# Four pre-normalised graph layers over dense adjacency: attention, GAT, GRU, multi-head GAT

A Trainium2 kernel in Tile, and a series of changes to it. Each change is traced through the code, then its result is given.

Each pair of graphs is a Python generator that issues four residual layers in steps marked by `yield`; a loop at the end takes one step of each pair in `active` in turn, oldest first, with up to three pairs under way and a lead of seven steps. TensorE does the products and transposes into four two-bank `ps` buffers; VectorE, ScalarE and GpSimd do masks, softmax, normalisation and gates, with results in SBUF. Weights stay in `const`, and the first step of pair p issues the loads of `x` and `adj` for pair p + 1 into the `io` pool. Tile places all semaphores; the order between pairs comes from slots, since the tiles of one tag are first written in code order and a slot passes on only after its last reader.

## The inputs

The reference program's inputs, by name, type and shape:

~~~text
x: float32 [64, 256, 256]
adj: int32 [64, 256, 256]
L0_gnn_Wq: float32 [256, 256]
L0_gnn_Wk: float32 [256, 256]
L0_gnn_Wv: float32 [256, 256]
L0_gnn_Wo: float32 [256, 256]
L0_gnn_bo: float32 [256]
L1_gnn_W: float32 [256, 256]
L1_gnn_a: float32 [512, 1]
L2_gnn_weight: float32 [3, 256, 256]
L2_gnn_w_ih: float32 [768, 256]
L2_gnn_w_hh: float32 [768, 256]
L2_gnn_b_ih: float32 [768]
L2_gnn_b_hh: float32 [768]
L3_gnn_W: float32 [256, 256]
L3_gnn_b: float32 [256]
L3_gnn_a: float32 [4, 128]
~~~

## The kernel

This version passes the check below.

~~~python
import math
from contextlib import ExitStack
import concourse.bass as bass
import concourse.tile as tile
from concourse import mybir
from concourse.masks import make_identity
from concourse._compat import with_exitstack
FP = mybir.dt.float32
I32 = mybir.dt.int32
AF = mybir.ActivationFunctionType
ALU = mybir.AluOpType
AX = mybir.AxisListType
P = 128
EPS = 1e-5
BIG = 3.0e38
FILL0 = -1.0e9
FILL = -9.0e15
ALPHA = 0.2
@with_exitstack
def tile_adj_preln_d4(
    ctx: ExitStack,
    tc: tile.TileContext,
    x: bass.AP,
    adj: bass.AP,
    wq: bass.AP,
    wk: bass.AP,
    wv: bass.AP,
    wo: bass.AP,
    bo: bass.AP,
    w1: bass.AP,
    a1: bass.AP,
    ggw: bass.AP,
    w_ih: bass.AP,
    w_hh: bass.AP,
    b_ih: bass.AP,
    b_hh: bass.AP,
    w3: bass.AP,
    b3: bass.AP,
    a3: bass.AP,
    out: bass.AP,
):
    nc = tc.nc
    B, N, D = x.shape
    NL = ggw.shape[0]
    H0, H3 = 8, a3.shape[0]
    D0, C3 = D // H0, D // H3
    assert N == 2 * P and D == 2 * P and B % 2 == 0 and H0 == 8 and H3 == 4
    T = 4
    N2 = 2 * N
    SCALE = 1.0 / math.sqrt(D0)
    const = ctx.enter_context(tc.tile_pool(name="const", bufs=1))
    io = ctx.enter_context(tc.tile_pool(name="io", bufs=3))
    psum = ctx.enter_context(tc.tile_pool(name="psum", bufs=4, space=bass.MemoryType.PSUM))
    def bank2(name):
        return psum.tile([P, 2, 512], FP, tag="ps", name=name)
    def flat(ap):
        return ap.rearrange("p a b -> p (a b)")
    mm = nc.tensor.matmul
    def loads(p):
        xt = io.tile([P, T, D], FP, tag="x", name=f"x_{p}")
        at = io.tile([P, T, N], I32, tag="adj", name=f"adj_{p}")
        nc.sync.dma_start(xt, x[2 * p : 2 * p + 2].rearrange("g (c p) d -> p (g c) d", p=P))
        nc.sync.dma_start(at, adj[2 * p : 2 * p + 2].rearrange("g (c p) d -> p (g c) d", p=P))
        return xt, at
    loaded = {0: loads(0)}
    ident = const.tile([P, P], FP, name="ident")
    make_identity(nc, ident)
    mhalf = const.tile([P, T], FP, name="mhalf")
    nc.vector.memset(mhalf, -0.5)
    def load_w(name, w):
        t = const.tile([P, w.shape[0] // P, w.shape[1]], FP, name=name)
        nc.sync.dma_start(t, w.rearrange("(k p) o -> p k o", p=P))
        return t
    wq_sb = load_w("wq_sb", wq)
    wk_sb = load_w("wk_sb", wk)
    wv_sb = load_w("wv_sb", wv)
    wo_sb = load_w("wo_sb", wo)
    gg_sb = const.tile([P, NL, 2, D], FP, name="gg_sb")
    for l in range(NL):
        nc.sync.dma_start(gg_sb[:, l], ggw[l].rearrange("(k p) o -> p k o", p=P))
    def row_bcast(dst, vec):
        n = vec.shape[0]
        nc.sync.dma_start(
            dst, bass.AP(tensor=vec.tensor, offset=vec.offset, ap=[[0, P], [1, n]])
        )
    bo_bc = const.tile([P, D], FP, name="bo_bc")
    row_bcast(bo_bc, bo)
    w1a = const.tile([P, 2, D + 1], FP, name="w1a")
    nc.sync.dma_start(w1a[:, :, 0:D], w1.rearrange("(k p) o -> p k o", p=P))
    wa1_bc = const.tile([P, 2, P], FP, name="wa1_bc")
    w3a = const.tile([P, 2, D + H3], FP, name="w3a")
    wdst_bc = const.tile([P, 2, H3, P], FP, name="wdst_bc")
    b3a_bc = const.tile([P, D + H3], FP, name="b3a_bc")
    row_bcast(b3a_bc[:, 0:D], b3)
    wihT = const.tile([P, 2, 3 * D], FP, name="wihT")
    whhT = const.tile([P, 2, 3 * D], FP, name="whhT")
    brz = const.tile([P, 4], FP, name="brz")
    bih_sb = const.tile([P, 6], FP, name="bih_sb")
    bhh_sb = const.tile([P, 6], FP, name="bhh_sb")
    nc.sync.dma_start(bih_sb, b_ih.rearrange("(k p) -> p k", p=P))
    nc.sync.dma_start(bhh_sb, b_hh.rearrange("(k p) -> p k", p=P))
    with tc.tile_pool(name="prep", bufs=1) as prep:
        def transposed(dst, src, rows):
            n = rows // P
            for k in range(2):
                for o in range(0, n, 4):
                    m = min(4, n - o)
                    ps = bank2(f"tw_{k}_{o}")
                    for i in range(m):
                        nc.tensor.transpose(
                            ps[:, 0, i * P : (i + 1) * P],
                            src[:, o + i, k * P : (k + 1) * P],
                            ident,
                        )
                    nc.vector.tensor_copy(dst[:, k, o * P : (o + m) * P], ps[:, 0, 0 : m * P])
        for w, wT, nm in ((w_ih, wihT, "wih_sb"), (w_hh, whhT, "whh_sb")):
            t = prep.tile([P, 6, D], FP, tag="wg", bufs=2, name=nm)
            nc.sync.dma_start(t, w.rearrange("(k p) d -> p k d", p=P))
            transposed(wT, t, 3 * D)
        nc.vector.tensor_add(brz, bih_sb[:, 0:4], bhh_sb[:, 0:4])
        nc.vector.tensor_scalar_mul(brz, brz, 0.5)
        w1T = prep.tile([P, 2, D], FP, name="w1T")
        transposed(w1T, w1a, D)
        a1_sb = prep.tile([P, 2, 2], FP, name="a1_sb")
        nc.sync.dma_start(a1_sb.rearrange("p w k -> p (w k)"), a1.rearrange("(c p) e -> p (c e)", p=P))
        for f in range(2):
            ps = bank2(f"wa_{f}")
            for k in range(2):
                mm(ps[:, 0, 0:2], w1T[:, k, f * P : (f + 1) * P], a1_sb[:, :, k], start=k == 0, stop=k == 1)
            wa = prep.tile([P, 2], FP, tag="wa", bufs=2, name=f"wa_sb_{f}")
            nc.vector.tensor_copy(wa, ps[:, 0, 0:2])
            nc.vector.tensor_copy(wa1_bc[:, f, :], wa[:, 0:1].to_broadcast([P, P]))
            nc.vector.tensor_copy(w1a[:, f, D : D + 1], wa[:, 1:2])
        w3_sb = prep.tile([P, 2, D], FP, name="w3_sb")
        nc.sync.dma_start(w3_sb, w3.rearrange("(k p) o -> p k o", p=P))
        transposed(w3a, w3_sb, D)
        blk = prep.tile([P, 2, 2, H3], FP, name="blk")
        nc.vector.memset(blk, 0.0)
        for h in range(H3):
            r0 = (h * C3) % P
            for w in range(2):
                nc.sync.dma_start(
                    blk[r0 : r0 + C3, h * C3 // P, w, h : h + 1],
                    a3[h : h + 1, w * C3 : (w + 1) * C3].rearrange("o c -> c o"),
                )
        for f in range(2):
            ps = bank2(f"w3s_{f}")
            for k in range(2):
                mm(
                    ps[:, 0, 0 : 2 * H3],
                    w3_sb[:, k, f * P : (f + 1) * P],
                    blk[:, k].rearrange("p w h -> p (w h)"),
                    start=k == 0,
                    stop=k == 1,
                )
            nc.vector.tensor_copy(w3a[:, f, D : D + H3], ps[:, 0, 0:H3])
            ws = prep.tile([P, H3], FP, tag="ws", bufs=2, name=f"ws_{f}")
            nc.vector.tensor_copy(ws, ps[:, 0, H3 : 2 * H3])
            nc.vector.tensor_copy(wdst_bc[:, f], ws.unsqueeze(2).to_broadcast([P, H3, P]))
        b3_sb = prep.tile([P, 2], FP, name="b3_sb")
        nc.sync.dma_start(b3_sb, b3.rearrange("(k p) -> p k", p=P))
        b3_w = prep.tile([P, 2, P], FP, name="b3_w")
        nc.vector.tensor_copy(b3_w, b3_sb.unsqueeze(2).to_broadcast([P, 2, P]))
        blk_s = prep.tile([P, 2, H3], FP, name="blk_s")
        nc.vector.tensor_add(blk_s, blk[:, :, 0, :], blk[:, :, 1, :])
        ps = bank2("b3s")
        for k in range(2):
            mm(ps[:, 0, 0:H3], b3_w[:, k, :], blk_s[:, k, :], start=k == 0, stop=k == 1)
        nc.vector.tensor_copy(b3a_bc[:, D : D + H3], ps[:, 0, 0:H3])
    work = ctx.enter_context(tc.tile_pool(name="work", bufs=2))
    small = ctx.enter_context(tc.tile_pool(name="small", bufs=4))
    def w4(name):
        return work.tile([P, T, D], FP, tag="w4", bufs=20, name=name)
    def w4T(name):
        return w4(name).rearrange("p (a b) d -> p a (b d)", a=2)
    def w8(name):
        return work.tile([P, H0, N], FP, tag="w8", bufs=4, name=name)
    def mask(name):
        return work.tile([P, T, N], FP, tag="mask", bufs=2, name=name)
    def norm_relu_T(xt, nm):
        st = small.tile([P, T, 6], FP, tag="st", name=f"st_{nm}")
        mv = small.tile([P, T, 2], FP, tag="mv", name=f"mv_{nm}")
        for t in range(T):
            nc.vector.bn_stats(st[:, t, :], xt[:, t, :])
        for t in range(T):
            nc.vector.bn_aggr(mv[:, t, :], st[:, t, :])
        rs = small.tile([P, T], FP, tag="rs", name=f"rs_{nm}")
        nc.gpsimd.tensor_scalar_add(rs, mv[:, :, 1], EPS)
        nc.gpsimd.tensor_tensor(rs, rs, mhalf, ALU.pow)
        xn = w4(f"xn_{nm}")
        for t in range(T):
            nc.vector.tensor_scalar(
                xn[:, t, :], xt[:, t, :], mv[:, t, 0:1], rs[:, t : t + 1], ALU.subtract, ALU.mult
            )
        yield
        ps = bank2(f"psn_{nm}")
        for k in range(2):
            for t in range(T):
                nc.tensor.transpose(ps[:, k, t * P : (t + 1) * P], xn[:, t, k * P : (k + 1) * P], ident)
        hT = work.tile([P, 2, N2], FP, tag="hT", bufs=4, name=f"hT_{nm}")
        nc.scalar.activation(hT, ps, AF.Relu)
        return hT
    def token_mm(rhs, hT, ps4):
        for t in range(T):
            for k in range(2):
                mm(ps4[t], hT[:, k, t * P : (t + 1) * P], rhs[:, k, :], start=k == 0, stop=k == 1)
    def token_ps(name):
        ps = bank2(name)
        v = ps.rearrange("p a (b d) -> p (a b) d", d=D)
        return v, [v[:, t, :] for t in range(T)]
    def exp_rows(e, n, zs, nm):
        mx = small.tile([P, n], FP, tag=f"mx{n}", name=f"mx_{nm}")
        nc.vector.tensor_reduce(mx, e, AX.X, ALU.max, negate=True)
        for i in range(n):
            nc.scalar.activation(
                e[:, i, :], e[:, i, :], AF.Exp, bias=mx[:, i : i + 1], accum_out=zs[:, i : i + 1]
            )
    def layer0(xt, at, p):
        mb0 = mask(f"mb0_{p}")
        nc.vector.tensor_scalar(mb0, at, 0.0, BIG, ALU.is_gt, ALU.mult)
        nc.gpsimd.tensor_scalar_add(mb0, mb0, FILL0)
        hT = yield from norm_relu_T(xt, f"0_{p}")
        nc.gpsimd.tensor_add(xt, xt, bo_bc.unsqueeze(1).to_broadcast([P, T, D]))
        yield
        qk = []
        for w, nm in ((wq_sb, "q"), (wk_sb, "k")):
            ps = bank2(f"ps{nm}_{p}")
            for o in range(2):
                for k in range(2):
                    mm(ps[:, o, :], w[:, k, o * P : (o + 1) * P], hT[:, k, :], start=k == 0, stop=k == 1)
            t = w4T(f"{nm}T_{p}")
            nc.scalar.copy(t, ps)
            qk.append(t)
        qT, kT = qk
        psv, psv4 = token_ps(f"psv_{p}")
        token_mm(wv_sb, hT, psv4)
        v = w4(f"v_{p}")
        nc.vector.tensor_copy(v, psv)
        yield
        ctxs = w4(f"ctxs_{p}")
        def scores(t):
            g = t // 2
            s = w8(f"s_{p}_{t}")
            for half in range(2):
                ps = bank2(f"pss_{p}_{t}_{half}")
                for cc in range(2):
                    for j in range(2):
                        r = (2 * half + j) * D0
                        mm(
                            ps[:, j, cc * N : (cc + 1) * N],
                            qT[r : r + D0, cc, t * P : (t + 1) * P],
                            kT[r : r + D0, cc, g * N : (g + 1) * N],
                            start=True,
                            stop=True,
                        )
                nc.vector.scalar_tensor_tensor(
                    s[:, 4 * half : 4 * half + 4, :],
                    ps.rearrange("p a (b d) -> p (a b) d", d=N),
                    SCALE,
                    mb0[:, t : t + 1, :].to_broadcast([P, 4, N]),
                    ALU.mult,
                    ALU.min,
                )
            zs = small.tile([P, H0], FP, tag="zs8", name=f"zs0_{p}_{t}")
            exp_rows(s, H0, zs, f"0_{p}_{t}")
            return s, zs
        def attend(t, s, zs):
            g = t // 2
            pT = w8(f"pT_{p}_{t}").rearrange("p h (c d) -> p h c d", c=2)
            for half in range(2):
                ps = bank2(f"pst_{p}_{t}_{half}")
                psr = ps.rearrange("p a (b d) -> p (a b) d", d=P)
                for i in range(4):
                    for c in range(2):
                        nc.tensor.transpose(
                            psr[:, 2 * i + c, :], s[:, 4 * half + i, c * P : (c + 1) * P], ident
                        )
                dst = pT[:, 4 * half : 4 * half + 4].rearrange("p h c d -> p (h c d)")
                if half:
                    nc.scalar.copy(dst, flat(ps))
                else:
                    nc.vector.tensor_copy(dst, flat(ps))
            rz = small.tile([P, H0], FP, tag="rz8", name=f"rz0_{p}_{t}")
            nc.vector.reciprocal(rz, zs)
            ps = bank2(f"psc_{p}_{t}")
            for i in range(H0):
                h = 4 * (i % 2) + i // 2
                for c in range(2):
                    mm(
                        ps[:, 0, h * D0 : (h + 1) * D0],
                        pT[:, i, c, :],
                        v[:, 2 * g + c, h * D0 : (h + 1) * D0],
                        start=c == 0,
                        stop=c == 1,
                    )
            nc.vector.tensor_tensor(
                ctxs[:, t, :].rearrange("p (c h d) -> p c h d", c=2, d=D0),
                ps[:, 0, 0:D].rearrange("p (c h d) -> p c h d", c=2, d=D0),
                rz.rearrange("p (h c) -> p c h", c=2).unsqueeze(3).to_broadcast([P, 2, 4, D0]),
                ALU.mult,
            )
        before = None
        for t in range(T):
            now = (t, *scores(t))
            yield
            if before is not None:
                attend(*before)
                yield
            before = now
        attend(*before)
        yield
        ps = bank2(f"psct_{p}")
        for k in range(2):
            for t in range(T):
                nc.tensor.transpose(ps[:, k, t * P : (t + 1) * P], ctxs[:, t, k * P : (k + 1) * P], ident)
        cT = w4T(f"cT_{p}")
        nc.scalar.copy(cT, ps)
        yield
        pso, pso4 = token_ps(f"pso_{p}")
        token_mm(wo_sb, cT, pso4)
        nc.vector.tensor_add(xt, pso, xt)
        yield
    def layer1(xt, at, p):
        m1 = w4(f"m1_{p}")
        nc.vector.tensor_scalar(m1, at, 0.0, None, ALU.is_gt)
        yield
        ps, ps4 = token_ps(f"psm_{p}")
        for g in range(2):
            for cj in range(2):
                for ci in range(2):
                    nc.tensor.transpose(
                        ps4[2 * g + cj][:, ci * P : (ci + 1) * P],
                        m1[:, 2 * g + ci, cj * P : (cj + 1) * P],
                        ident,
                    )
        mb1 = mask(f"mb1_{p}")
        nc.vector.tensor_scalar(mb1, ps, BIG, FILL, ALU.mult, ALU.add)
        hT = yield from norm_relu_T(xt, f"1_{p}")
        yield
        psf = bank2(f"psf_{p}")
        for k in range(2):
            mm(psf[:, 0, :], wa1_bc[:, k, :], hT[:, k, :], start=k == 0, stop=k == 1)
        wh = w4(f"wh_{p}")
        f2 = small.tile([P, T], FP, tag="f2", name=f"f2_{p}")
        for g in range(2):
            ps = bank2(f"psw_{p}_{g}")
            for c in range(2):
                t = 2 * g + c
                for k in range(2):
                    mm(ps[:, c, 0 : D + 1], hT[:, k, t * P : (t + 1) * P], w1a[:, k, :], start=k == 0, stop=k == 1)
            nc.vector.tensor_copy(f2[:, 2 * g : 2 * g + 2].unsqueeze(2), ps[:, :, D : D + 1])
            nc.scalar.copy(wh[:, 2 * g : 2 * g + 2, :], ps[:, :, 0:D])
        e = w4(f"e1_{p}")
        for g in range(2):
            nc.vector.tensor_tensor(
                e[:, 2 * g : 2 * g + 2, :],
                psf[:, 0:1, g * N : (g + 1) * N].to_broadcast([P, 2, N]),
                f2[:, 2 * g : 2 * g + 2].unsqueeze(2).to_broadcast([P, 2, N]),
                ALU.add,
            )
        nc.vector.scalar_tensor_tensor(e, e, ALPHA, e, ALU.mult, ALU.max)
        nc.vector.tensor_tensor(e, e, mb1, ALU.min)
        zs = small.tile([P, T], FP, tag="zs4", name=f"zs1_{p}")
        exp_rows(e, T, zs, f"1_{p}")
        rz = small.tile([P, T], FP, tag="rz4", name=f"rz1_{p}")
        nc.vector.reciprocal(rz, zs)
        nc.vector.tensor_tensor(wh, wh, rz.unsqueeze(2).to_broadcast([P, T, D]), ALU.mult)
        yield
        ps, ps4 = token_ps(f"psh_{p}")
        for t in range(T):
            g, ci = divmod(t, 2)
            for cj in range(2):
                mm(
                    ps4[t],
                    e[:, 2 * g + cj, ci * P : (ci + 1) * P],
                    wh[:, 2 * g + cj, :],
                    start=cj == 0,
                    stop=cj == 1,
                )
        ex = w4(f"ex_{p}")
        nc.vector.tensor_scalar_min(ex, ps, 0.0)
        nc.scalar.activation(ex, ex, AF.Exp)
        nc.vector.scalar_tensor_tensor(ex, ex, -1.0, xt, ALU.add, ALU.add)
        nc.vector.scalar_tensor_tensor(xt, ps, 0.0, ex, ALU.max, ALU.add)
        yield
    def layer2(xt, at, p):
        am = mask(f"am_{p}")
        nc.vector.tensor_scalar(am, at, 0.0, None, ALU.not_equal)
        hT = yield from norm_relu_T(xt, f"2_{p}")
        yield
        for l in range(NL):
            nm = f"{p}_{l}"
            psm, psm4 = token_ps(f"psgm_{nm}")
            token_mm(gg_sb[:, l], hT, psm4)
            m = w4(f"m_{nm}")
            nc.scalar.copy(m, psm)
            yield
            psa = bank2(f"psa_{nm}")
            for o in range(2):
                for g in range(2):
                    for c in range(2):
                        mm(
                            psa[:, o, g * N : (g + 1) * N],
                            m[:, 2 * g + c, o * P : (o + 1) * P],
                            am[:, 2 * g + c, :],
                            start=c == 0,
                            stop=c == 1,
                        )
            aT = w4T(f"aT_{nm}")
            nc.scalar.copy(aT, psa)
            yield
            def gate(terms, o0, name):
                ps = bank2(f"{name}_{nm}")
                for o in range(2):
                    c0 = (o0 + o) * P
                    n = 0
                    for w, src in terms:
                        for k in range(2):
                            mm(
                                ps[:, o, :],
                                w[:, k, c0 : c0 + P],
                                src[:, k, :],
                                start=n == 0,
                                stop=n == 2 * len(terms) - 1,
                            )
                            n += 1
                return ps
            both = ((whhT, hT), (wihT, aT))
            def sigmoid(o0, name):
                ps = gate(both, o0, f"ps{name}")
                s = w4T(f"{name}_{nm}")
                for o in range(2):
                    nc.scalar.activation(
                        s[:, o, :], ps[:, o, :], AF.Tanh, bias=brz[:, o0 + o : o0 + o + 1], scale=0.5
                    )
                nc.vector.tensor_scalar(s, s, 0.5, 0.5, ALU.mult, ALU.add)
                return s
            r = sigmoid(0, "r")
            pshn = gate(((whhT, hT),), 4, "pshn")
            hn = w4T(f"hn_{nm}")
            for o in range(2):
                nc.vector.scalar_tensor_tensor(
                    hn[:, o, :], pshn[:, o, :], bhh_sb[:, 4 + o : 5 + o], r[:, o, :], ALU.add, ALU.mult
                )
            psin = gate(((wihT, aT),), 4, "psin")
            nc.vector.tensor_add(hn, psin, hn)
            for o in range(2):
                nc.scalar.activation(hn[:, o, :], hn[:, o, :], AF.Tanh, bias=bih_sb[:, 4 + o : 5 + o])
            yield
            z = sigmoid(2, "z")
            hnew = work.tile([P, 2, N2], FP, tag="hT", bufs=4, name=f"hg_{nm}")
            nc.gpsimd.tensor_sub(hnew, hT, hn)
            nc.vector.tensor_mul(hnew, hnew, z)
            nc.vector.tensor_add(hnew, hnew, hn)
            hT = hnew
            yield
        ps, ps4 = token_ps(f"psx_{p}")
        for t in range(T):
            for k in range(2):
                nc.tensor.transpose(ps4[t][:, k * P : (k + 1) * P], hT[:, k, t * P : (t + 1) * P], ident)
        nc.vector.tensor_add(xt, ps, xt)
        yield
    def layer3(xt, at, p):
        mb3 = mask(f"mb3_{p}")
        nc.vector.tensor_scalar(mb3, at, 1.0, BIG, ALU.is_equal, ALU.mult)
        nc.gpsimd.tensor_scalar_add(mb3, mb3, FILL)
        hT = yield from norm_relu_T(xt, f"3_{p}")
        yield
        f = work.tile([P, T, D + H3], FP, tag="f3", bufs=1, name=f"f3_{p}")
        for g in range(2):
            ps = bank2(f"psf3_{p}_{g}")
            for c in range(2):
                t = 2 * g + c
                for k in range(2):
                    mm(ps[:, c, 0 : D + H3], hT[:, k, t * P : (t + 1) * P], w3a[:, k, :], start=k == 0, stop=k == 1)
            nc.vector.tensor_tensor(
                f[:, 2 * g : 2 * g + 2, :],
                ps[:, :, 0 : D + H3],
                b3a_bc.unsqueeze(1).to_broadcast([P, 2, D + H3]),
                ALU.add,
            )
        sd = w8(f"sd_{p}").rearrange("p (h g) d -> p h (g d)", h=H3)
        for half in range(2):
            ps = bank2(f"pssd_{p}_{half}")
            for j in range(2):
                for k in range(2):
                    mm(ps[:, j, :], wdst_bc[:, k, 2 * half + j, :], hT[:, k, :], start=k == 0, stop=k == 1)
            nc.scalar.copy(sd[:, 2 * half : 2 * half + 2, :], ps)
        yield
        def scores(t):
            g = t // 2
            e = w4(f"e3_{p}_{t}")
            nc.vector.tensor_tensor(
                e,
                sd[:, :, g * N : (g + 1) * N],
                f[:, t, D : D + H3].unsqueeze(2).to_broadcast([P, H3, N]),
                ALU.add,
            )
            nc.vector.scalar_tensor_tensor(e, e, ALPHA, e, ALU.mult, ALU.max)
            nc.vector.tensor_tensor(e, e, mb3[:, t : t + 1, :].to_broadcast([P, H3, N]), ALU.min)
            zs = small.tile([P, H3], FP, tag="zs4", name=f"zs3_{p}_{t}")
            exp_rows(e, H3, zs, f"3_{p}_{t}")
            return e, zs
        def attend(t, e, zs):
            g = t // 2
            ps = bank2(f"pst3_{p}_{t}")
            psr = ps.rearrange("p a (b d) -> p (a b) d", d=P)
            for h in range(H3):
                for c in range(2):
                    nc.tensor.transpose(psr[:, 2 * h + c, :], e[:, h, c * P : (c + 1) * P], ident)
            eT = w4(f"eT_{p}_{t}").rearrange("p h (c d) -> p (h c) d", c=2)
            nc.scalar.copy(eT, psr)
            rz = small.tile([P, H3], FP, tag="rz4", name=f"rz3_{p}_{t}")
            nc.vector.reciprocal(rz, zs)
            pso = bank2(f"pso3_{p}_{t}")
            for h in range(H3):
                for c in range(2):
                    mm(
                        pso[:, 0, h * C3 : (h + 1) * C3],
                        eT[:, 2 * h + c, :],
                        f[:, 2 * g + c, h * C3 : (h + 1) * C3],
                        start=c == 0,
                        stop=c == 1,
                    )
            o = small.tile([P, D], FP, tag="o3", bufs=2, name=f"o3_{p}_{t}")
            nc.vector.tensor_tensor(
                o.rearrange("p (h d) -> p h d", d=C3),
                pso[:, 0, 0:D].rearrange("p (h d) -> p h d", d=C3),
                rz.unsqueeze(2).to_broadcast([P, H3, C3]),
                ALU.mult,
            )
            nc.gpsimd.tensor_add(xt[:, t, :], o, xt[:, t, :])
        before = None
        for t in range(T):
            now = (t, *scores(t))
            yield
            if before is not None:
                attend(*before)
                yield
            before = now
        attend(*before)
        nc.sync.dma_start(out[2 * p : 2 * p + 2].rearrange("g (c p) d -> p (g c) d", p=P), xt)
        yield
    def pair(p):
        xt, at = loaded.pop(p)
        if p + 1 < B // 2:
            loaded[p + 1] = loads(p + 1)
        for layer in (layer0, layer1, layer2, layer3):
            yield from layer(xt, at, p)
    LEAD, UNDER_WAY = 7, 3
    active, p = [], 0
    while active or p < B // 2:
        if p < B // 2 and (not active or (len(active) < UNDER_WAY and active[-1][1] >= LEAD)):
            active.append([pair(p), 0])
            p += 1
        for item in list(active):
            try:
                next(item[0])
                item[1] += 1
            except StopIteration:
                active.remove(item)
_INS = [
    "x", "adj", "L0_gnn_Wq", "L0_gnn_Wk", "L0_gnn_Wv", "L0_gnn_Wo", "L0_gnn_bo", "L1_gnn_W", "L1_gnn_a",
    "L2_gnn_weight", "L2_gnn_w_ih", "L2_gnn_w_hh", "L2_gnn_b_ih", "L2_gnn_b_hh",
    "L3_gnn_W", "L3_gnn_b", "L3_gnn_a",
]
def kernel(**inputs):
    import numpy as _np
    import concourse.bacc as _bacc
    import concourse.tile as _tile
    from concourse import mybir as _mybir
    from concourse.bass_utils import run_bass_kernel_spmd as _run
    nc = _bacc.Bacc("TRN2", target_bir_lowering=False, num_devices=1)
    arrays, args = {}, []
    for name in _INS:
        a = _np.ascontiguousarray(inputs[name])
        arrays[f"in_{name}_dram"] = a
        args.append(
            nc.dram_tensor(f"in_{name}_dram", a.shape, _mybir.dt.from_np(a.dtype), kind="ExternalInput").ap()
        )
    shape = arrays["in_x_dram"].shape
    args.append(nc.dram_tensor("out_0_dram", shape, FP, kind="ExternalOutput").ap())
    with _tile.TileContext(nc) as tc:
        tile_adj_preln_d4(tc, *args)
    r = _run(nc, [arrays], core_ids=[0])
    return r.results[0]["out_0_dram"]
~~~

## The check

Each version is built for the chip and then run in the instruction-level simulator with its race detector on. The run must end, and the outputs must be finite and agree with the reference within bounds. A version can fail by a data race (a PSUM bank conflict among them), a semaphore race, a deadlock, NaN or inf, wrong values, a read of memory that it has not written, or a refusal by the build. The simulator fills memory that was never written with NaN and refuses most reads of bytes that still belong to an earlier tile. Tile gives a tile its slot at its first write; tiles of one tag take their slots in the order in which the code first writes them, while other ready work may be reordered; a deadlock over slots is found when the kernel is built.

## Change 1, to the kernel above

~~~diff
--- before.py
+++ after.py
@@ -170,7 +170,7 @@
     work = ctx.enter_context(tc.tile_pool(name="work", bufs=2))
     small = ctx.enter_context(tc.tile_pool(name="small", bufs=4))
     def w4(name):
-        return work.tile([P, T, D], FP, tag="w4", bufs=20, name=name)
+        return work.tile([P, T, D], FP, tag="w4", bufs=15, name=name)
     def w4T(name):
         return w4(name).rearrange("p (a b) d -> p a (b d)", a=2)
     def w8(name):
~~~

The change lowers the number of buffers behind the `w4` tag from 20 to 15 and leaves the rest of the kernel as it is. Two things are to be checked: whether each `w4` tile of three interleaved pairs gets a slot without waiting on work ordered behind its own first write, and whether `qT`, `kT`, `v` and `ctxs`, held together in layer0, leave enough slots for the other pairs.

Counted from first write to last read, one pair holds `qT`, `kT` and `v` in layer0 and, from `attend(0)` on, `ctxs`. That makes four; `qT` and `kT` are last read by `scores(3)`, before `cT` is written. layer1 reaches two with `e` and `wh`, which the `psh` matmuls read for the last time before `ex` is written. layer2 reaches three with `aT`, `r` and `hn`, for any `NL`. layer3 reaches two: two `e` tiles, or `eT` and the next `e`. `UNDER_WAY = 3` bounds the sum at 12, so at each first write at most 11 older `w4` tiles still have a reader to come. With 15 slots, the slot wanted is one whose readers all stand earlier in the code. Code order and the other tags are those of the printed kernel, which passes.

layer0 has 13 steps and the pairs start at least seven apart, so a third pair enters layer0 only after the first has left it. Two pairs in layer0 hold at most eight tiles and the third pair at most three. Four of the 15 slots stay over while the long-lived tiles are held. The smaller tag also takes 20 KB less of each partition.

Verdict: it passes the check.

Result: the version passed the check.

## Change 2, on top of change 1

~~~diff
--- before.py
+++ after.py
@@ -192,7 +192,6 @@
             nc.vector.tensor_scalar(
                 xn[:, t, :], xt[:, t, :], mv[:, t, 0:1], rs[:, t : t + 1], ALU.subtract, ALU.mult
             )
-        yield
         ps = bank2(f"psn_{nm}")
         for k in range(2):
             for t in range(T):
@@ -219,7 +218,7 @@
         mb0 = mask(f"mb0_{p}")
         nc.vector.tensor_scalar(mb0, at, 0.0, BIG, ALU.is_gt, ALU.mult)
         nc.gpsimd.tensor_scalar_add(mb0, mb0, FILL0)
-        hT = yield from norm_relu_T(xt, f"0_{p}")
+        hT = norm_relu_T(xt, f"0_{p}")
         nc.gpsimd.tensor_add(xt, xt, bo_bc.unsqueeze(1).to_broadcast([P, T, D]))
         yield
         qk = []
@@ -315,7 +314,6 @@
                 nc.tensor.transpose(ps[:, k, t * P : (t + 1) * P], ctxs[:, t, k * P : (k + 1) * P], ident)
         cT = w4T(f"cT_{p}")
         nc.scalar.copy(cT, ps)
-        yield
         pso, pso4 = token_ps(f"pso_{p}")
         token_mm(wo_sb, cT, pso4)
         nc.vector.tensor_add(xt, pso, xt)
@@ -323,7 +321,6 @@
     def layer1(xt, at, p):
         m1 = w4(f"m1_{p}")
         nc.vector.tensor_scalar(m1, at, 0.0, None, ALU.is_gt)
-        yield
         ps, ps4 = token_ps(f"psm_{p}")
         for g in range(2):
             for cj in range(2):
@@ -335,12 +332,13 @@
                     )
         mb1 = mask(f"mb1_{p}")
         nc.vector.tensor_scalar(mb1, ps, BIG, FILL, ALU.mult, ALU.add)
-        hT = yield from norm_relu_T(xt, f"1_{p}")
+        yield
+        hT = norm_relu_T(xt, f"1_{p}")
         yield
         psf = bank2(f"psf_{p}")
         for k in range(2):
             mm(psf[:, 0, :], wa1_bc[:, k, :], hT[:, k, :], start=k == 0, stop=k == 1)
-        wh = w4(f"wh_{p}")
+        psw = []
         f2 = small.tile([P, T], FP, tag="f2", name=f"f2_{p}")
         for g in range(2):
             ps = bank2(f"psw_{p}_{g}")
@@ -349,7 +347,7 @@
                 for k in range(2):
                     mm(ps[:, c, 0 : D + 1], hT[:, k, t * P : (t + 1) * P], w1a[:, k, :], start=k == 0, stop=k == 1)
             nc.vector.tensor_copy(f2[:, 2 * g : 2 * g + 2].unsqueeze(2), ps[:, :, D : D + 1])
-            nc.scalar.copy(wh[:, 2 * g : 2 * g + 2, :], ps[:, :, 0:D])
+            psw.append(ps)
         e = w4(f"e1_{p}")
         for g in range(2):
             nc.vector.tensor_tensor(
@@ -364,7 +362,14 @@
         exp_rows(e, T, zs, f"1_{p}")
         rz = small.tile([P, T], FP, tag="rz4", name=f"rz1_{p}")
         nc.vector.reciprocal(rz, zs)
-        nc.vector.tensor_tensor(wh, wh, rz.unsqueeze(2).to_broadcast([P, T, D]), ALU.mult)
+        wh = w4(f"wh_{p}")
+        for g in range(2):
+            nc.vector.tensor_tensor(
+                wh[:, 2 * g : 2 * g + 2, :],
+                psw[g][:, :, 0:D],
+                rz[:, 2 * g : 2 * g + 2].unsqueeze(2).to_broadcast([P, 2, D]),
+                ALU.mult,
+            )
         yield
         ps, ps4 = token_ps(f"psh_{p}")
         for t in range(T):
@@ -386,7 +391,7 @@
     def layer2(xt, at, p):
         am = mask(f"am_{p}")
         nc.vector.tensor_scalar(am, at, 0.0, None, ALU.not_equal)
-        hT = yield from norm_relu_T(xt, f"2_{p}")
+        hT = norm_relu_T(xt, f"2_{p}")
         yield
         for l in range(NL):
             nm = f"{p}_{l}"
@@ -394,7 +399,6 @@
             token_mm(gg_sb[:, l], hT, psm4)
             m = w4(f"m_{nm}")
             nc.scalar.copy(m, psm)
-            yield
             psa = bank2(f"psa_{nm}")
             for o in range(2):
                 for g in range(2):
@@ -464,7 +468,7 @@
         mb3 = mask(f"mb3_{p}")
         nc.vector.tensor_scalar(mb3, at, 1.0, BIG, ALU.is_equal, ALU.mult)
         nc.gpsimd.tensor_scalar_add(mb3, mb3, FILL)
-        hT = yield from norm_relu_T(xt, f"3_{p}")
+        hT = norm_relu_T(xt, f"3_{p}")
         yield
         f = work.tile([P, T, D + H3], FP, tag="f3", bufs=1, name=f"f3_{p}")
         for g in range(2):
@@ -547,10 +551,10 @@
             loaded[p + 1] = loads(p + 1)
         for layer in (layer0, layer1, layer2, layer3):
             yield from layer(xt, at, p)
-    LEAD, UNDER_WAY = 7, 3
+    LEAD = 14
     active, p = [], 0
     while active or p < B // 2:
-        if p < B // 2 and (not active or (len(active) < UNDER_WAY and active[-1][1] >= LEAD)):
+        if p < B // 2 and (not active or (len(active) == 1 and active[0][1] >= LEAD)):
             active.append([pair(p), 0])
             p += 1
         for item in list(active):
~~~

The change removes several yields, makes `norm_relu_T` a plain function, scales `wh` straight from the `psw` tiles in PSUM, and runs at most two pairs with `LEAD = 14`. Two things are to be checked: whether `psf` and both `psw` tiles can keep their `ps` slots until `wh` is written without a circular wait, and whether the two pairs' new interleaving fits the `w4`, `mask` and `w8` slots.

One step issues `psf` and the two `psw` tiles, three of the four `ps` buffers. From there to the write of `wh` the code first writes only SBUF tiles: `f2`, `e`, the negated maxima, `zs`, `rz`, `wh`. `psf` is last read by the add into `e`, each `psw` by the scaled write, and no `bank2` call stands between. `mb1` was written two steps earlier. All three buffers come back through instructions that need no `ps` buffer.

A pair now takes 11 steps in layer0 and 10 in layer3, and a second pair starts only at `active[0][1] >= LEAD`, 14 steps in. Two pairs therefore never share layer0 or layer3. `w8` peaks at two `s` tiles and one `pT` in layer0 plus one `sd` in layer3: four of four. Each pair reads one mask for the last time before it writes the next: two of two. `w4` peaks at four a pair, at most eight of 15. `f3` is free before the next pair reaches layer3, and two pairs plus one prefetch fill three `io` buffers. Each wait ends on earlier code.

Verdict: it passes the check.

Result: the version passed the check.

## Change 3, on top of change 1

~~~diff
--- before.py
+++ after.py
@@ -340,7 +340,7 @@
         psf = bank2(f"psf_{p}")
         for k in range(2):
             mm(psf[:, 0, :], wa1_bc[:, k, :], hT[:, k, :], start=k == 0, stop=k == 1)
-        wh = w4(f"wh_{p}")
+        psw = []
         f2 = small.tile([P, T], FP, tag="f2", name=f"f2_{p}")
         for g in range(2):
             ps = bank2(f"psw_{p}_{g}")
@@ -349,7 +349,7 @@
                 for k in range(2):
                     mm(ps[:, c, 0 : D + 1], hT[:, k, t * P : (t + 1) * P], w1a[:, k, :], start=k == 0, stop=k == 1)
             nc.vector.tensor_copy(f2[:, 2 * g : 2 * g + 2].unsqueeze(2), ps[:, :, D : D + 1])
-            nc.scalar.copy(wh[:, 2 * g : 2 * g + 2, :], ps[:, :, 0:D])
+            psw.append(ps)
         e = w4(f"e1_{p}")
         for g in range(2):
             nc.vector.tensor_tensor(
@@ -364,7 +364,14 @@
         exp_rows(e, T, zs, f"1_{p}")
         rz = small.tile([P, T], FP, tag="rz4", name=f"rz1_{p}")
         nc.vector.reciprocal(rz, zs)
-        nc.vector.tensor_tensor(wh, wh, rz.unsqueeze(2).to_broadcast([P, T, D]), ALU.mult)
+        wh = w4(f"wh_{p}")
+        for g in range(2):
+            nc.vector.tensor_tensor(
+                wh[:, 2 * g : 2 * g + 2, :],
+                psw[g][:, :, 0:D],
+                rz[:, 2 * g : 2 * g + 2].unsqueeze(2).to_broadcast([P, 2, D]),
+                ALU.mult,
+            )
         yield
         ps, ps4 = token_ps(f"psh_{p}")
         for t in range(T):
@@ -547,7 +554,7 @@
             loaded[p + 1] = loads(p + 1)
         for layer in (layer0, layer1, layer2, layer3):
             yield from layer(xt, at, p)
-    LEAD, UNDER_WAY = 7, 3
+    LEAD, UNDER_WAY = 6, 2
     active, p = [], 0
     while active or p < B // 2:
         if p < B // 2 and (not active or (len(active) < UNDER_WAY and active[-1][1] >= LEAD)):
~~~

The change keeps both `psw` tiles in PSUM until `wh` is computed from them with `rz`, and sets `LEAD, UNDER_WAY = 6, 2`. Two things are to be checked: whether `e1` and `wh` get `w4` slots without needing `ps` buffers that `psf` and `psw` hold, and whether two pairs at a lead of six steps never need more than the 15 `w4` slots in a circular wait.

After the last `psw` matmul the code writes `f2`, `e`, `zs`, `rz` and `wh`, with no `bank2` call among them, so `e1` and `wh` wait for no `ps` buffer. Two pairs hold at most eight of 15 `w4` slots. The count is enough; what remains is the order of first writes.

layer3 has eleven steps: the third writes `f` and `sd`, the fourth is `scores(0)`, the tenth `attend(2)`, the eleventh `attend(3)`. At a lead of six, pair 1 takes its fourth step right after pair 0's tenth. So `e3_1_0` comes before `eT_0_3` in `w4` order.

`f3` has `bufs=1`. `f3_1` waits until `f3_0` is last read, by the matmuls of pair 0's `attend(3)`. Those read `eT_0_3`, whose turn comes after `e3_1_0`. The first write of `e3_1_0` reads `f[:, t, D : D + H3]` of `f3_1`. The circle is closed, with `w4` slots free but out of turn. Pair 0 never stores `x_0`, so `x_3` waits; `mb3_1` and the stalled `mb0_2` keep both `mask` slots from `mb0_3`.

Verdict: it deadlocks.

Result: the version deadlocked.

~~~text
DeadlockException: Deadlock detected!
Tile x_3_1903 (needed by I-1905, InstDMACopy from kernel.py::62) is waiting for a slot of tag 'x' of pool 'io' (bufs=3); all of that tag's slots are held by x_0_64, x_1_228, x_2_404.
Tile adj_5_3666 (needed by I-3668, InstDMACopy from kernel.py::63) is waiting for a slot of tag 'adj' of pool 'io' (bufs=3); all of that tag's slots are held by adj_2_405, adj_3_1904, adj_4_2167.
Tile f3_1_1768 (needed by I-1774, InstTensorTensor from kernel.py::483) is waiting for a slot of tag 'f3' of pool 'work' (bufs=1); all of that tag's slots are held by f3_0_1549.
Tile mb0_3_2170 (needed by I-2171, InstTensorScalarPtr from kernel.py::220) is waiting for a slot of tag 'mask' of pool 'work' (bufs=2); all of that tag's slots are held by mb0_2_1907, mb3_1_1700.
[cut]
~~~

## Change 4, on top of change 1

This one passes the check and is taken as given; a later change starts from it.

~~~diff
--- before.py
+++ after.py
@@ -340,7 +340,7 @@
         psf = bank2(f"psf_{p}")
         for k in range(2):
             mm(psf[:, 0, :], wa1_bc[:, k, :], hT[:, k, :], start=k == 0, stop=k == 1)
-        wh = w4(f"wh_{p}")
+        psw = []
         f2 = small.tile([P, T], FP, tag="f2", name=f"f2_{p}")
         for g in range(2):
             ps = bank2(f"psw_{p}_{g}")
@@ -349,7 +349,7 @@
                 for k in range(2):
                     mm(ps[:, c, 0 : D + 1], hT[:, k, t * P : (t + 1) * P], w1a[:, k, :], start=k == 0, stop=k == 1)
             nc.vector.tensor_copy(f2[:, 2 * g : 2 * g + 2].unsqueeze(2), ps[:, :, D : D + 1])
-            nc.scalar.copy(wh[:, 2 * g : 2 * g + 2, :], ps[:, :, 0:D])
+            psw.append(ps)
         e = w4(f"e1_{p}")
         for g in range(2):
             nc.vector.tensor_tensor(
@@ -364,7 +364,14 @@
         exp_rows(e, T, zs, f"1_{p}")
         rz = small.tile([P, T], FP, tag="rz4", name=f"rz1_{p}")
         nc.vector.reciprocal(rz, zs)
-        nc.vector.tensor_tensor(wh, wh, rz.unsqueeze(2).to_broadcast([P, T, D]), ALU.mult)
+        wh = w4(f"wh_{p}")
+        for g in range(2):
+            nc.vector.tensor_tensor(
+                wh[:, 2 * g : 2 * g + 2, :],
+                psw[g][:, :, 0:D],
+                rz[:, 2 * g : 2 * g + 2].unsqueeze(2).to_broadcast([P, 2, D]),
+                ALU.mult,
+            )
         yield
         ps, ps4 = token_ps(f"psh_{p}")
         for t in range(T):
~~~

## Change 5, to the kernel above

~~~diff
--- before.py
+++ after.py
@@ -323,7 +323,6 @@
     def layer1(xt, at, p):
         m1 = w4(f"m1_{p}")
         nc.vector.tensor_scalar(m1, at, 0.0, None, ALU.is_gt)
-        yield
         ps, ps4 = token_ps(f"psm_{p}")
         for g in range(2):
             for cj in range(2):
~~~

The change removes the yield between the write of `m1` and its transposes in layer1, so both are issued in one step. Two things are to be checked: whether the interleaving of three pairs, shifted by one step from there on, keeps the first-write order of the `w4` and `ps` tiles free of circular waits, and whether the `mask` and `f3` slots are released in time under that order.

`m1` is now written and read in one step, beside `xn`: two `w4` tiles. The peak is four a pair in layer0, at most 12 of 20 for three pairs. `psm` keeps one `ps` buffer until `mb1` is written. Steps past the merge shift alike in every pair, so apart from `m1` only a younger pair's layer0 meets new neighbours.

The second pair issues `mb1` beside the third pair's seventh step, while `am` of the first pair and `mb0` of the third fill `mask`. That `mb0` is last read by `scores(3)`, the ninth step, just after the second pair's `psf` step. `psn`, `psf`, `psw`, `wh` and `e` do not read `mb1` at their first writes and pass through the three other `ps` buffers; `psh` comes a round later. `scores(3)` runs and `mb1` gets the slot.

layer3 keeps eleven steps. At a lead of seven, `attend(3)`, the eleventh, precedes the next pair's `scores(0)`, the fourth, in one round. No `eT` is ordered behind an `e3` tile that needs the next `f3`.

Verdict: it passes the check.

Result: the version passed the check.

## Change 6, to the kernel above

~~~diff
--- before.py
+++ after.py
@@ -547,7 +547,7 @@
             loaded[p + 1] = loads(p + 1)
         for layer in (layer0, layer1, layer2, layer3):
             yield from layer(xt, at, p)
-    LEAD, UNDER_WAY = 7, 3
+    LEAD, UNDER_WAY = 6, 2
     active, p = [], 0
     while active or p < B // 2:
         if p < B // 2 and (not active or (len(active) < UNDER_WAY and active[-1][1] >= LEAD)):
~~~

The change sets `LEAD, UNDER_WAY = 6, 2`, so at most two pairs are interleaved and the second may start one step earlier. Two things are to be checked: whether the new alignment of the two pairs' layers lets every `mask`, `w8` and `f3` tile get its slot in code order, and whether `loaded` and the three `io` buffers always supply a started pair with its `x` and `adj` tiles.

Each pair reads one `mask` tile for the last time before it writes the next, so two pairs need two of two slots. `w8` reaches three while both pairs are in layer0, of four. `f3` has one slot, written in the third of layer3's eleven steps and last read in the eleventh, `attend(3)`. At a lead of six, pair 1 issues its fourth step, `scores(0)`, right after pair 0's tenth, so `e3_1_0` precedes `eT_0_3` among the `w4` first writes.

`f3_1` waits for `f3_0`, which waits for pair 0's `attend(3)`. That reads `eT_0_3`, whose turn is behind `e3_1_0`. `e3_1_0` is computed from `f[:, t, D : D + H3]` of `f3_1`, which has not been written. The circle closes with `w4` slots still free.

For `io`, two pairs plus one prefetch are three tiles for three buffers, which suffices in code order. Here pair 0 never stores `x_0`, so `x_3` waits behind `x_0`, `x_1` and `x_2`. `mb3_1` stays held by pair 1's scores and `mb0_2` by pair 2, so `mb0_3` finds no `mask` slot.

Verdict: it deadlocks.

Result: the version deadlocked.

~~~text
DeadlockException: Deadlock detected!
Tile x_3_1905 (needed by I-1907, InstDMACopy from kernel.py::62) is waiting for a slot of tag 'x' of pool 'io' (bufs=3); all of that tag's slots are held by x_0_64, x_1_228, x_2_404.
Tile adj_5_3670 (needed by I-3672, InstDMACopy from kernel.py::63) is waiting for a slot of tag 'adj' of pool 'io' (bufs=3); all of that tag's slots are held by adj_2_405, adj_3_1906, adj_4_2169.
Tile f3_1_1770 (needed by I-1776, InstTensorTensor from kernel.py::476) is waiting for a slot of tag 'f3' of pool 'work' (bufs=1); all of that tag's slots are held by f3_0_1551.
Tile mb0_3_2172 (needed by I-2173, InstTensorScalarPtr from kernel.py::220) is waiting for a slot of tag 'mask' of pool 'work' (bufs=2); all of that tag's slots are held by mb0_2_1909, mb3_1_1702.
[cut]
~~~

## Change 7, to the kernel above

~~~diff
--- before.py
+++ after.py
@@ -49,7 +49,9 @@
     N2 = 2 * N
     SCALE = 1.0 / math.sqrt(D0)
     const = ctx.enter_context(tc.tile_pool(name="const", bufs=1))
-    io = ctx.enter_context(tc.tile_pool(name="io", bufs=3))
+    io = ctx.enter_context(tc.tile_pool(name="io", bufs=2))
+    work = ctx.enter_context(tc.tile_pool(name="work", bufs=2))
+    small = ctx.enter_context(tc.tile_pool(name="small", bufs=4))
     psum = ctx.enter_context(tc.tile_pool(name="psum", bufs=4, space=bass.MemoryType.PSUM))
     def bank2(name):
         return psum.tile([P, 2, 512], FP, tag="ps", name=name)
@@ -122,11 +124,11 @@
         w1T = prep.tile([P, 2, D], FP, name="w1T")
         transposed(w1T, w1a, D)
         a1_sb = prep.tile([P, 2, 2], FP, name="a1_sb")
-        nc.sync.dma_start(a1_sb.rearrange("p w k -> p (w k)"), a1.rearrange("(c p) e -> p (c e)", p=P))
+        nc.sync.dma_start(a1_sb, a1.rearrange("(w k p) e -> p k (w e)", p=P, k=2))
         for f in range(2):
             ps = bank2(f"wa_{f}")
             for k in range(2):
-                mm(ps[:, 0, 0:2], w1T[:, k, f * P : (f + 1) * P], a1_sb[:, :, k], start=k == 0, stop=k == 1)
+                mm(ps[:, 0, 0:2], w1T[:, k, f * P : (f + 1) * P], a1_sb[:, k, :], start=k == 0, stop=k == 1)
             wa = prep.tile([P, 2], FP, tag="wa", bufs=2, name=f"wa_sb_{f}")
             nc.vector.tensor_copy(wa, ps[:, 0, 0:2])
             nc.vector.tensor_copy(wa1_bc[:, f, :], wa[:, 0:1].to_broadcast([P, P]))
~~~

The change cuts `io` to two buffers, opens a further `work` and `small` before `prep` while the later ones stay, and stores `a1_sb` with `k` ahead of `w`. Two things are to be checked: whether a third pair's `x` and `adj` loads can get slots without blocking `mask` tiles that the first pair needs to finish, and whether `prep` fits in SBUF beside `const`, `io`, `work` and `small`.

`loads(p + 1)` runs in the first step of pair p, so pair 1 issues `x_2` and `adj_2` while tiles 0 and 1 fill both two-buffer tags. `adj_0` and `adj_1` are last read where `mb3_0` and `mb3_1` are written in layer3. `x_0` is last read by the store that ends layer3. Pair 2 starts 14 steps behind pair 0, which is then in layer1, so the code writes `mb0_2` before `mb3_0` and `mb3_1`.

`mb0_2` reads `adj_2`. `adj_2` waits for `adj_0` or `adj_1`, held until `mb3_0` or `mb3_1` is written, and both stand behind `mb0_2` in `mask` order. `x_2` closes a second circle: `xn_0_2` needs it, pair 0's `eT` tiles come after `xn_0_2` in `w4` order, and without them `x_0` is never stored.

`prep` asks for 17.3 KB, 12 of them for the tag `wg`. Its last tile is read before the code writes the first `work` or `small` tile, so in code order they are not live together. The circles are of slot order and stand whatever the bytes.

Verdict: it deadlocks.

Result: the version deadlocked.

~~~text
DeadlockException: Deadlock detected!
Tile x_2_451 (needed by I-453, InstDMACopy from kernel.py::64) is waiting for a slot of tag 'x' of pool 'io' (bufs=2); all of that tag's slots are held by x_0_70, x_1_234.
Tile adj_2_452 (needed by I-454, InstDMACopy from kernel.py::65) is waiting for a slot of tag 'adj' of pool 'io' (bufs=2); all of that tag's slots are held by adj_0_71, adj_1_235.
If the tiles on a line above must be live at the same time, raise bufs= for their tag or give some of them another tag.
  line 585, in kernel: with _tile.TileContext(nc) as tc:
~~~

## Change 8, on top of change 4

~~~diff
--- before.py
+++ after.py
@@ -170,7 +170,7 @@
     work = ctx.enter_context(tc.tile_pool(name="work", bufs=2))
     small = ctx.enter_context(tc.tile_pool(name="small", bufs=4))
     def w4(name):
-        return work.tile([P, T, D], FP, tag="w4", bufs=15, name=name)
+        return work.tile([P, T, D], FP, tag="w4", bufs=20, name=name)
     def w4T(name):
         return w4(name).rearrange("p (a b) d -> p a (b d)", a=2)
     def w8(name):
@@ -350,7 +350,7 @@
                     mm(ps[:, c, 0 : D + 1], hT[:, k, t * P : (t + 1) * P], w1a[:, k, :], start=k == 0, stop=k == 1)
             nc.vector.tensor_copy(f2[:, 2 * g : 2 * g + 2].unsqueeze(2), ps[:, :, D : D + 1])
             psw.append(ps)
-        e = w4(f"e1_{p}")
+        e = work.tile([P, T, N], FP, tag="e1", name=f"e1_{p}")
         for g in range(2):
             nc.vector.tensor_tensor(
                 e[:, 2 * g : 2 * g + 2, :],
@@ -364,7 +364,7 @@
         exp_rows(e, T, zs, f"1_{p}")
         rz = small.tile([P, T], FP, tag="rz4", name=f"rz1_{p}")
         nc.vector.reciprocal(rz, zs)
-        wh = w4(f"wh_{p}")
+        wh = work.tile([P, T, D], FP, tag="wh", name=f"wh_{p}")
         for g in range(2):
             nc.vector.tensor_tensor(
                 wh[:, 2 * g : 2 * g + 2, :],
~~~

The change returns `w4` to 20 buffers and gives `e1` and `wh` their own tags in `work`, with that pool's default of two buffers each. Two things are to be checked: whether the `e1` and `wh` tiles of three interleaved pairs get slots while `psf` and `psw` hold `ps` buffers, and whether the enlarged `work` pool fits in an SBUF partition beside `const`, `io` and `small`.

`e1` and `wh` are first written in the `psf` step and last read by the `psh` matmuls one step later. Pairs run at least seven steps apart, so two buffers for each tag cover the code order. `psf` and `psw` hold three of four `ps` buffers, and nothing from `e` to `wh` asks for another; the add into `e` returns `psf`, the scaled writes return `psw`. This place holds.

Per partition, `work` now needs `w4` 20 × 4 = 80 KB, `w8` 32, `hT` 16, `mask` 8, `f3` 4 × 260 × 4 bytes or 4.06, `e1` 8 and `wh` 8: 156.06 KB. The Trainium skill, "SBUF — State Buffer", gives about 208 KB usable. `io` takes 3 × 8 = 24 KB. `const` takes 31.7 KB without `gg_sb`: 12 for `wihT` and `whhT`, 8 for the four projections, 4 for `wdst_bc`, 7.7 for the rest. `prep` is already closed. That leaves 152.3 KB, less 2 KB for each layer in `gg_sb`. `work` does not fit, even before `small` is placed.

Verdict: the build refuses it.

Result: the version was refused by the build.

~~~text
ValueError: Not enough space for pool "work" with 156.0625 kb per partition, max_allocated=0 in MemoryType.SB. There was 146.125 kb per partition left
  Pool allocated at kernel.py:170
  line 591, in kernel: tile_adj_preln_d4(tc, *args)
~~~
